# Two expert-gated low-rank linear layers fused by Strassen-style matrix products

A Trainium2 kernel in raw Bass, and a series of changes to it. Each change is traced through the code, then its result is given.

The kernel first multiplies the two layers' weights block by block in seven Strassen-style products, each operand split into a high and a low float32r part, and then applies the result to pairs of 128-token tiles. In each pair the tensor engine gathers wide block sums in PSUM banks 0 to 3 and narrow tails in banks 4 and 5, adding low-rank terms by `lora` and gated terms by `mixed`. The scalar engine rounds operands and copies some sums out, the vector engine makes the low parts, the gates and the remaining sums, Pool builds constants, and the sync queue loads tokens and stores rows. Pairs 0, 1 and the last are written out separately, with a loop over the pairs between them. Explicit semaphores, counted per pair once the pairs begin, order the hand-overs between engines.

## The inputs

The reference program's inputs, by name, type and shape:

~~~text
x: float32 [32, 64, 1024]
itok_B_0_7: int32 [32]
L0_cond_W: float32 [1024, 1024]
L0_cond_Wr: float32 [8, 1024]
L0_cond_A: float32 [8, 16, 1024]
L0_cond_B: float32 [8, 1024, 16]
L0_ffn_W: float32 [1024, 1024]
L0_ffn_b: float32 [1024]
L0_ffn_A: float32 [4, 8, 1024]
L0_ffn_Bm: float32 [4, 1024, 8]
L0_ffn_Wr: float32 [4, 1024]
~~~

## The kernel

This version passes the check below. Parts that the changes do not touch are left out, as marked.

~~~python
import concourse.bass as bass
from concourse import mybir
from contextlib import ExitStack
def adaln_ffn_kernel(nc, part_2, part_1, part_3, part_4, tokens, gate_proj, mix_rows, language, out):
    F32 = mybir.dt.float32
    F32R = mybir.dt.float32r
    I32 = mybir.dt.int32
    U32 = mybir.dt.uint32
    ALU = mybir.AluOpType
    ACT = mybir.ActivationFunctionType
    AX = mybir.AxisListType
    P = 128
    BANK = 512
    D = out.shape[1]
    KC = D // P
    HALF = KC // 2
    TILES = out.shape[0] // P
    PAIRS = TILES // 2
    E1 = 8
    ER1 = gate_proj.shape[2] - E1
    R1 = ER1 // E1
    E2 = 4
    MIX = mix_rows.shape[0]
    ER2 = (MIX - 2) // 3
    R2 = ER2 // E2
    SMALL2 = E2 + ER2
    LANG_BIAS = 5.0
    HB = part_4.shape[2]
    HZ = D // 2
    HSEC = HB - HZ
    ROWS_A = HALF * P
    MCOLS = 2 * HB
    WIDE = 354
    HTAIL = HB - WIDE
    ZT = HZ - WIDE
    GH = (ER1 + E1) // 2
    NARROW = GH + HTAIL
    GATE_AT = WIDE - GH
    SEC_AT = GH + ZT
    STORED = 3 * P
    CUT = (0, 2 * P, HB)
    WARM_UP = 8
    STEPS_F = 7 * HALF
    RING = 6
    Q_P2, Q_P1, Q_P5, Q_P3, Q_P6, Q_P7, Q_P4 = range(7)
    C22, C11, C12, C21 = range(4)
    B11, B22, B21 = range(3)
    T1, T2, T3, T4 = range(4)
    S2, S1, S3, S4 = range(4)
    S_MADE = {S2: 2, S1: 2, S3: 3, S4: 4}
    S_NO_FIRST = {S2: 1, S1: 2, S3: 3, S4: 4}
    S_NO = {S2: 1, S3: 2, S1: 3, S4: 4}
    BANK_A, BANK_B, BANK_C, BANK_D, BANK_T, BANK_U, BANK_WARM = 3, 0, 1, 2, 4, 7, 7
    BANK_NA, BANK_NB, BANK_NC = 6, 7, 4
    FIRST_BANK = (0, 0, 1, 1)
    SECOND_BANK = (2, 3, 6, 7)
    RT_BANK = 4
    ctx = ExitStack()
    with ctx:
        def sb(name, shape, dt=F32):
            return ctx.enter_context(nc.sbuf_tensor(name, shape, dt))
        def sem(name):
            return ctx.enter_context(nc.semaphore(name))
# ... lines 64 to 68 left out
        with nc.sbuf_tensor("c_plain", [P, 4, HALF, HB], F32) as c_plain:
# ... lines 70 to 73 left out
        ident = sb("ident", [P, P])
        lang_i = sb("lang_i", [P, TILES], I32)
        lang_f = sb("lang_f", [P, TILES])
        expert_no = sb("expert_no", [P, E1])
        lang_bias = sb("lang_bias", [P, TILES, E1])
        logits = sb("logits", [P, 2, E1])
        top = sb("top", [P, 2, E1])
# ... lines 81 to 93 left out
        vt = sb("vt", [MIX, 2, P], F32R)
        rows = sb("rows", [P, 2, D])
        with nc.sbuf_tensor("bt_high", [P, KC, P], F32R) as bt_high, \
                nc.sbuf_tensor("bt_low", [P, KC, P], F32R) as bt_low:
            pass
        stage = sb("stage", [P, 2, D])
        IN_W = ROWS_A + P + HB
        with nc.sbuf_tensor("in_1", [P, HALF, IN_W], F32) as in_1, \
                nc.sbuf_tensor("in_2", [P, HALF, IN_W], F32) as in_2, \
                nc.sbuf_tensor("in_3", [P, HALF, 2 * ROWS_A + HB], F32) as in_3, \
                nc.sbuf_tensor("in_4", [P, HALF, HB], F32) as in_4, \
                nc.sbuf_tensor("a_sum", [P, HALF, ROWS_A], F32) as a_sum, \
                nc.sbuf_tensor("a_high", [P, RING, ROWS_A], F32R) as a_high, \
                nc.sbuf_tensor("a_low", [P, RING, ROWS_A], F32R) as a_low, \
                nc.sbuf_tensor("b_high", [P, RING, HB], F32R) as b_high, \
                nc.sbuf_tensor("b_low", [P, RING, HB], F32R) as b_low:
# ... lines 110 to 114 left out
        def block_pair(n, name, highs, lows):
            highs[n] = sb(name + "_high", [P, HALF, WIDE], F32R)
            lows[n] = sb(name + "_low", [P, HALF, WIDE], F32R)
        block_pair(B22, "c22", cw_high, cw_low)
        block_pair(T2, "t2", t_high, t_low)
# ... lines 120 to 125 left out
        vt_plain = sb("vt_plain", [ER2, 2, P])
        sb("unused", [P, HALF * (2 * IN_W + 2 * ROWS_A + HB) - 4 * KC * P - 6 * HALF * WIDE - 4 * HALF * P
                      - 2 * (ER1 + P + ER2 + 2 * HSEC + P)])
        block_pair(B11, "c11", cw_high, cw_low)
# ... lines 130 to 135 left out
        sums = ctx.enter_context(nc.psum_tensor("sums", [P, 8, BANK], F32))
# ... lines 137 to 149 left out
        A_OF = {Q_P2: a12, Q_P1: a11, Q_P5: s1, Q_P3: s4, Q_P6: s2, Q_P7: s3, Q_P4: a22}
        B_OF = {Q_P2: b21, Q_P1: b11, Q_P5: t1, Q_P3: b22, Q_P6: t2, Q_P7: t3, Q_P4: t4}
        LOW_RANK = {Q_P2: HALF, Q_P1: 0, Q_P5: 0, Q_P3: HALF}
# ... lines 153 to 162 left out
        TN_ORDER = (T1, T3, T2, T4)
# ... lines 164 to 273 left out
        v_turned = sem("v_turned")
        v_rounded = sem("v_rounded")
        vt_ready = sem("vt_ready")
        tails_done = sem("tails_done")
        a_done = sem("a_done")
        b_done = sem("b_done")
        c_done = sem("c_done")
        d_done = sem("d_done")
        tails_out = sem("tails_out")
        a_out = sem("a_out")
        b_out = sem("b_out")
        c_out = sem("c_out")
        d_out = sem("d_out")
        stored = [sem("stored_0"), sem("stored_1")]
        stored_a = sem("stored_a")
        ones_made = sem("ones_made")
        s_first = stage[:, :, :].rearrange("p t (h k c) -> p (t h) k c", h=2, c=P)
        def as_f32(t):
            return t.bitcast(F32)
        def bank(n, a=0, b=WIDE):
            return sums[:, n, a:b]
        def narrow_bank(n):
            return sums[:, n, 0:NARROW]
        def tails(a, b):
            return sums[:, BANK_T:BANK_T + 2, 0:2 * NARROW].rearrange("p t (h c) -> p t h c", h=2)[:, :, :, a:b]
        def tail_of_tile(t, a, b):
            return sums[:, BANK_T + t, 0:2 * NARROW].rearrange("p (h c) -> p h c", h=2)[:, :, a:b]
        def z_of(t, a, b):
            return t.rearrange("p (h c) -> p h c", h=2)[:, :, a:b]
        rows_tail = rows[:, :, :].rearrange("p t (h c) -> p t h c", h=2)[:, :, :, WIDE:HZ]
        def wide_at(h):
            return slice(h * HZ, h * HZ + WIDE)
        def row_tile(dt):
            at = (dt + 2) % HALF * P
            return slice(at, at + P)
        def of_step(n):
            return n // HALF, n % HALF
        def row_sums(dt, p, a=0, b=None):
            b = CUT[p + 1] - CUT[p] if b is None else b
            if p == 0:
                return sums[:, FIRST_BANK[dt], dt % 2 * CUT[1] + a:dt % 2 * CUT[1] + b]
            return sums[:, SECOND_BANK[dt], a:b]
        def rt_sums(p, a=0, b=None):
            b = CUT[p + 1] - CUT[p] if b is None else b
            return sums[:, RT_BANK + p, a:b]
        def two_tiles(lower, p):
            if p == 0:
                return sums[:, FIRST_BANK[2 * lower], :].rearrange("p (t c) -> p t c", t=2)
            n = SECOND_BANK[2 * lower]
            return sums[:, n:n + 2, 0:HB - CUT[1]]
        def two_rows(c, lower, p):
            return c_plain[:, c, 2 * lower:2 * lower + 2, CUT[p]:CUT[p + 1]]
        def wide_of(c):
            return c_plain[:, c, :, 0:WIDE]
        def tail_of(c):
            return c_plain[:, c, :, WIDE:HB]
        def tail_part(t, c):
            h = HALF if c in (C21, C22) else 0
            return t[:, h:h + HALF, 1 if c in (C12, C22) else 0, GH:NARROW]
        def narrow_of(c):
            return c_plain[:, c, :, GATE_AT:HB]
        def ut_plain_at(partitions, c, n):
            h, c = divmod(c, P // 2)
            return narrow[partitions, :, h, c:c + n]
        def ut_plain_half(h):
            return narrow[:, :, h, 0:P // 2]
        def half_of(t, h):
            return t[:, :, h * P // 2:(h + 1) * P // 2]
        def stored_at(h):
            return slice(h * HZ, h * HZ + STORED)
        def sync_program(sp):
            sp.dma_start(in_2[:, 0, 2 * P:ROWS_A], part_2[0, :, 2 * P:ROWS_A]).then_inc(here_2_first[0], 16)
# ... lines 346 to 357 left out
            for odd in range(2):
                sp.dma_start(rows[:, odd, :], tokens[odd]).then_inc(x_here[odd], 16)
            def load_pair(j):
                sp.wait_ge(s_made, 4 * j)
                for odd in range(2):
                    sp.wait_ge(x_split[odd], j)
                    sp.dma_start(stage[:, odd, :], tokens[2 * j + odd]).then_inc(x_here[odd], 16)
            def store(j):
                sp.wait_ge(tails_out, j + 1)
                sp.wait_ge(a_out, j + 1)
                sp.wait_ge(c_out, j + 1)
                sp.dma_start(out[bass.ds(2 * j * P, P), :], rows[:, 0, :]).then_inc(stored[0], 16)
                sp.wait_ge(b_out, j + 1)
                sp.wait_ge(d_out, j + 1)
                sp.dma_start(out[bass.ds((2 * j + 1) * P, P), :], rows[:, 1, :]).then_inc(stored[1], 16)
            def store_last(j):
                def block_out(t, h):
                    at = stored_at(h)
                    return sp.dma_start(out[(2 * j + t) * P:(2 * j + t + 1) * P, at], rows[:, t, at])
                def tail_out(t):
                    return sp.dma_start(z_of(out[(2 * j + t) * P:(2 * j + t + 1) * P, :], STORED, HZ),
                                        z_of(rows[:, t, :], STORED, HZ))
                sp.wait_ge(tails_out, j + 1)
                tail_out(0).then_inc(stored[0], 16)
                tail_out(1).then_inc(stored[1], 16)
                sp.wait_ge(d_out, j + 1)
                block_out(1, 1).then_inc(stored[1], 16)
                sp.wait_ge(b_out, j + 1)
                block_out(1, 0).then_inc(stored[1], 16)
                sp.wait_ge(c_out, j + 1)
                block_out(0, 1).then_inc(stored[0], 16)
            sp.wait_ge(s_split, 4)
            load_pair(1)
            sp.wait_ge(cw_split, 3)
            sp.wait_ge(t_split, 4)
            for c in (C11, C12, C22, C21):
                k = HALF if c in (C21, C22) else 0
                a = GH if c in (C12, C22) else 0
                sp.dma_start(c_plain[:, c, :, GATE_AT:WIDE], gate_proj[:, k:k + HALF, a:a + GH])\
                    .then_inc(gate_again, 16)
            with sp.Fori(0, PAIRS - 2) as j:
                load_pair(j + 2)
                store(j)
            store(PAIRS - 2)
            store_last(PAIRS - 1)
        def gpsimd_program(pool):
            nc.gpsimd.memset(ident[:, :], 0.0).then_inc(ident_made, 1)
# ... lines 405 to 407 left out
            nc.gpsimd.iota(expert_no[:, :], pattern=[[1, E1]], base=0, channel_multiplier=0,
                           allow_small_or_imprecise_dtypes=True).then_inc(expert_made, 1)
            nc.gpsimd.memset(mix_is_low[:, :], 0.0).then_inc(mask_made, 1)
            pool.wait_ge(mask_made, 1)
# ... lines 412 to 423 left out
        def scalar_program(act):
# ... lines 425 to 428 left out
            def copy(out_, in_):
                return nc.scalar.activation(out_, in_, ACT.Copy)
# ... lines 431 to 437 left out
            def round_step(n):
# ... lines 439 to 441 left out
                if q == Q_P2:
                    act.wait_ge(here_2[k], 16)
                elif q == Q_P1:
                    act.wait_ge(here_1[k], 16)
                elif q == Q_P5:
                    act.wait_ge(f_s1, k + 1)
                    act.wait_ge(f_t1, k + 1)
                elif q == Q_P3:
                    act.wait_ge(f_s4, k + 1)
                    act.wait_ge(here_4[k], 16)
                elif q == Q_P6:
                    act.wait_ge(f_s2, k + 1)
                    act.wait_ge(f_t2, k + 1)
                elif q == Q_P7:
                    act.wait_ge(f_s3, k + 1)
                    act.wait_ge(f_t3, k + 1)
                else:
                    act.wait_ge(f_t4, k + 1)
                ins = copy(a_high[:, n % RING, :], A_OF[q][:, k, :])
# ... lines 461 to 467 left out
            def copy_out(q, c):
                for lower in range(2):
                    act.wait_ge(lower_done if lower else upper_done, q + 1)
                    for p in range(2):
                        copy(two_rows(c, lower, p), two_tiles(lower, p)).then_inc(copied_out, 1)
            def round_x(j, odd, x=stage):
                act.wait_ge(x_here[odd], 16 * j + 16)
                copy(st_high[:, odd, :, :].rearrange("p k c -> p (k c)"), x[:, odd, :]).then_inc(x_rounded[odd], 1)
            def round_s(j, n, plain=s_plain):
                act.wait_ge(s_made, 4 * j + S_MADE[n])
                copy(s_high[:, n, :, :], plain[:, n, :, :]).then_inc(s_rounded, 1)
            def round_tail(c):
                copy(tail_part(ct_high, c), tail_of(c)).then_inc(ct_rounded, 1)
            def round_block(n, c):
                copy(cw_high[n][:, :, :], wide_of(c)).then_inc(cw_rounded, 1)
            def round_t(n, c):
                copy(t_high[n][:, :, :], wide_of(c)).then_inc(t_rounded, 1)
# ... lines 485 to 517 left out
            round_step(20)
            round_x(0, 0, rows)
            round_x(0, 1, rows)
            for n in range(21, 23):
                round_step(n)
# ... lines 523 to 548 left out
            def round_tn(n, made):
                act.wait_ge(made, 1)
                copy(tn_high[n], narrow_of(C12 if n == T3 else C11)).then_inc(tn_rounded, 1)
            def round_next(j, n, done):
                act.wait_ge(done, j)
                round_s(j, n)
            def pair(j, first=False, second=False, last=False):
# ... lines 556 to 563 left out
                if steady:
                    act.wait_ge(tails_out, j)
                    act.wait_ge(p1n_done, j - 1)
                    copy(narrow[:, 1, 0, :], narrow_bank(BANK_NA)).then_inc(r1n_read, 1)
# ... lines 568 to 574 left out
                if not first:
                    act.wait_ge(stored[1], 16 * j)
                act.wait_ge(p1_done, j + 1)
                copy(rows[:, 1, wide_at(0)], bank(BANK_A)).then_inc(r1_read, 1)
                if first:
                    act.wait_ge(t4_made, 1)
# ... lines 581 to 590 left out
                if steady and not last:
                    copy(half_of(ut_high, 1), ut_plain_half(1)).then_inc(ut_high_ready, 1)
                else:
                    copy(ut_high[:, :, :], ut_psum).then_inc(ut_high_ready, 1)
                if second:
# ... lines 596 to 606 left out
                copy(vt[2 * ER2:3 * ER2, :, :], vt_plain[0:ER2, :, :])
                copy(vt[0:ER2, :, :], vt_plain[0:ER2, :, :]).then_inc(v_rounded, 1)
                if not first and not last:
                    round_next(j + 1, S3, p7_done)
                if not steady:
                    if not first:
                        act.wait_ge(stored[0], 16 * j)
                    act.wait_ge(tails_done, j + 1)
                    copy(rows_tail, tails(GH, SEC_AT)).then_inc(tails_out, 1)
                if not last:
                    act.wait_ge(p4_done, j + 1)
                    round_x(j + 1, 1)
                if not first:
                    act.wait_ge(stored[0], 16 * j)
                act.wait_ge(a_done, j + 1)
                copy(rows[:, 0, wide_at(0)], bank(BANK_A)).then_inc(a_out, 1)
                if first:
                    round_next(j + 1, S2, p6_done)
                    round_next(j + 1, S3, p7_done)
                if not last:
                    round_next(j + 1, S1, p5_done)
            pair(0, first=True)
            pair(1, second=True)
            with act.Fori(2, PAIRS - 1) as j:
                pair(j)
            pair(PAIRS - 1, last=True)
            act.wait_ge(a_out, PAIRS)
            act.wait_ge(tails_out, PAIRS)
            act.dma_start(out[(TILES - 2) * P:(TILES - 1) * P, stored_at(0)], rows[:, 0, stored_at(0)])\
                .then_inc(stored_a, 16)
        def vector_program(dve):
            dve.wait_ge(ident_made, 2)
            nc.vector.tensor_scalar(vt[3 * ER2:MIX, :, :], ident[3 * ER2:MIX, :].unsqueeze(1).to_broadcast([2, 2, P]),
                                    0.0, 1.0, ALU.mult, ALU.add).then_inc(ones_made, 1)
            def low_part(dst, src, high):
                return nc.vector.tensor_tensor(dst, src, as_f32(high), ALU.subtract)
            def minus(dst, a, b):
                return nc.vector.tensor_tensor(dst, a, b, ALU.subtract)
            dve.wait_ge(here_2_first[1], 16)
            nc.vector.tensor_copy(b_high[:, 0, 0:CUT[1]], b21[:, 0, 0:CUT[1]]).then_inc(first_b_high, 1)
            dve.wait_ge(first_high, 1)
            low_part(a_low[:, 0, 2 * P:ROWS_A], a12[:, 0, 2 * P:ROWS_A], a_high[:, 0, 2 * P:ROWS_A])\
                .then_inc(first_low, 1)
            dve.wait_ge(first_b_high, 1)
            low_part(b_low[:, 0, 0:CUT[1]], b21[:, 0, 0:CUT[1]], b_high[:, 0, 0:CUT[1]]).then_inc(first_low, 1)
# ... lines 652 to 657 left out
            def split_step(n):
                q, k = of_step(n)
                dve.wait_ge(op_a_high, n)
                low_part(a_low[:, n % RING, :], A_OF[q][:, k, :], a_high[:, n % RING, :])
                if q in (Q_P2, Q_P1):
                    c = LOW_RANK[q] + k
                    low_part(bt_low[:, c, :], low_rank_in[q][:, k, :], bt_high[:, c, :])
                dve.wait_ge(op_b_high, n - 1)
                low_part(b_low[:, n % RING, :], B_OF[q][:, k, :], b_high[:, n % RING, :]).then_inc(op_split, 1)
# ... lines 667 to 672 left out
            def make_s1_t1(k):
                dve.wait_ge(here_3[k], 16)
                nc.vector.tensor_tensor(s1[:, k, :], a21[:, k, :], a22[:, k, :], ALU.add).then_inc(f_s1, 1)
                minus(t1[:, k, :], b12[:, k, :], b11[:, k, :]).then_inc(f_t1, 1)
            def make_s2(k):
                dve.wait_ge(f_s1, k + 1)
                minus(s2[:, k, :], s1[:, k, :], a11[:, k, :]).then_inc(f_s2, 1)
            def make_s4(k, n=1):
                dve.wait_ge(f_s2, k + n)
                minus(s4[:, k:k + n, :], a12[:, k:k + n, :], s2[:, k:k + n, :]).then_inc(f_s4, n)
            def make_t2(k, n=1):
                for i in range(k, k + n):
                    dve.wait_ge(here_4[i], 16)
                dve.wait_ge(f_t1, k + n)
                minus(t2[:, k:k + n, :], b22[:, k:k + n, :], t1[:, k:k + n, :]).then_inc(f_t2, n)
            def make_s3():
                dve.wait_ge(f_s1, HALF)
                minus(s3, a11, a21).then_inc(f_s3, HALF)
            def make_t3():
                dve.wait_ge(f_t1, HALF)
                minus(t3, b22, b12).then_inc(f_t3, HALF)
            def make_t4():
                dve.wait_ge(f_t2, HALF)
                minus(t4, b21, t2).then_inc(f_t4, HALF)
            def add_out(q, c, lower, onto):
                if lower:
                    dve.wait_ge(stepped, (q + 1) * HALF)
                else:
                    dve.wait_ge(upper_done, q + 1)
                for p in range(2):
                    nc.vector.tensor_tensor(two_rows(c, lower, p), two_tiles(lower, p), two_rows(onto, lower, p),
                                            ALU.add).then_inc(added_out, 1)
            def split_x(j, odd, x=stage):
                dve.wait_ge(x_rounded[odd], j + 1)
                low_part(st_low[:, odd, :, :].rearrange("p k c -> p (k c)"), x[:, odd, :],
                         st_high[:, odd, :, :].rearrange("p k c -> p (k c)")).then_inc(x_split[odd], 1)
            def split_s(j, n, plain=s_plain, no=S_NO):
                dve.wait_ge(s_rounded, 4 * j + no[n])
                low_part(s_low[:, n, :, :], plain[:, n, :, :], s_high[:, n, :, :]).then_inc(s_split, 1)
            TAIL_ORDER = (C11, C12, C22, C21)
            def add_s(j, n, plain, x=stage):
                def block_of(odd, h):
                    return x[:, odd, h * HALF * P:(h + 1) * HALF * P]
                def s_of(n):
                    return plain[:, n, :, :].rearrange("p k c -> p (k c)")
                if n == S1:
# ... lines 719 to 722 left out
                    nc.vector.tensor_tensor(s_of(S1), block_of(1, 0), block_of(1, 1), ALU.add).then_inc(s1_made, 1)
                elif n == S2:
                    dve.wait_ge(s1_made, j + 1)
                    minus(s_of(S2), s_of(S1), block_of(0, 0)).then_inc(s_made, 2)
                elif n == S3:
                    minus(s_of(S3), block_of(0, 0), block_of(1, 0)).then_inc(s_made, 1)
                else:
                    dve.wait_ge(s_made, 4 * j + 2)
                    minus(s_of(S4), block_of(0, 1), s_of(S2)).then_inc(s_made, 1)
            MADE = (S1, S2, S3, S4)
            def split_tail(c):
                dve.wait_ge(ct_rounded, TAIL_ORDER.index(c) + 1)
                low_part(tail_part(ct_low, c), tail_of(c), tail_part(ct_high, c)).then_inc(ct_split, 1)
            def split_block(n, c):
                dve.wait_ge(cw_rounded, n + 1)
                low_part(cw_low[n][:, :, :], wide_of(c), cw_high[n][:, :, :]).then_inc(cw_split, 1)
            def split_t(n, c):
                dve.wait_ge(t_rounded, n + 1)
                low_part(t_low[n][:, :, :], wide_of(c), t_high[n][:, :, :]).then_inc(t_split, 1)
            def make_t(dst, a, b, made):
                minus(wide_of(dst), wide_of(a), wide_of(b)).then_inc(made, 1)
# ... lines 744 to 781 left out
            split_step(14)
            dve.wait_ge(copied_out, 4 * (Q_P1 + 1))
            nc.vector.tensor_tensor(c_plain[:, C11, :, :], c_plain[:, C11, :, :], c_plain[:, C21, :, :], ALU.add)\
                .then_inc(c11_made, 1)
            dve.wait_ge(c11_made, 1)
            add_identity(C11).then_inc(c11_made, 1)
            dve.wait_ge(mix_high, 1)
            dve.wait_ge(mask_made, 4)
            nc.vector.tensor_scalar(mix_in, mix_in, mix_is_low[0:MIX, 0:1], None, ALU.mult).then_inc(mix_masked, 1)
            dve.wait_ge(mix_masked, 1)
            nc.vector.scalar_tensor_tensor(out=mix[:, :], in0=as_f32(mix[:, :]), scalar=mix_sign[0:MIX, 0:1],
                                           in1=mix_in, op0=ALU.mult, op1=ALU.add).then_inc(mix_split, 1)
            split_step(15)
            make_t3()
            dve.wait_ge(lang_made, 1)
            dve.wait_ge(expert_made, 1)
            nc.vector.tensor_tensor(lang_bias[:, :, :], lang_f[:, :].unsqueeze(2).to_broadcast([P, TILES, E1]),
                                    expert_no[:, :].unsqueeze(1).to_broadcast([P, TILES, E1]),
                                    ALU.is_equal).then_inc(lang_matched, 1)
            split_tail(C11)
            split_step(16)
            make_t4()
            for n in range(17, 20):
                split_step(n)
            dve.wait_ge(copied_out, 4 * (Q_P5 + 1))
            add_identity(C22).then_inc(ident_added, 1)
            dve.wait_ge(stepped, (Q_P3 + 1) * HALF)
            for n in MADE:
                add_s(0, n, s_first, rows)
            dve.wait_ge(c0_rounded, 2)
            low_part(c0_low[:, 1, 0:CUT[1]], rt_sums(0), c0_high[:, 1, 0:CUT[1]])
            low_part(c0_low[:, 1, CUT[1]:HB], rt_sums(1), c0_high[:, 1, CUT[1]:HB]).then_inc(c0_split, 1)
            split_step(20)
            split_x(0, 0, rows)
            split_x(0, 1, rows)
            split_step(21)
            split_step(22)
# ... lines 819 to 849 left out
            def make_tn(dst, a, b, made):
                minus(narrow_of(dst), narrow_of(a), narrow_of(b)).then_inc(made, 1)
            def split_tn(n):
                dve.wait_ge(tn_rounded, TN_ORDER.index(n) + 1)
                low_part(tn_low[n], narrow_of(C12 if n == T3 else C11), tn_high[n]).then_inc(tn_split, 1)
            def add_sums(dst, n, onto):
                return nc.vector.tensor_tensor(dst, n, onto, ALU.add)
            STEPS = 10
            BLOCK = 32
# ... lines 859 to 867 left out
            def pair(j, first=False, second=False, last=False):
# ... lines 869 to 872 left out
                def link(ins):
                    step[0] += 1
                    ins.then_inc(vec, 1)
                    dve.wait_ge(vec, base + step[0])
                def next_s(n):
                    if not last:
                        add_s(j + 1, n, s_plain)
# ... lines 880 to 941 left out
                HE = E1 // 2
                for t in range(2):
                    proj = narrow[:, t, :, 0:HE * R1] if steady else tail_of_tile(t, 0, HE * R1)
                    ins = nc.vector.scalar_tensor_tensor(
                        out=u[:, t, :].rearrange("p (h e r) -> p h e r", h=2, e=HE),
# ... lines 947 to 954 left out
                def add_u3():
                    if not first:
                        dve.wait_ge(stored[1], 16 * j)
                    dve.wait_ge(p7_done, j + 1)
                    add_sums(rows[:, 1, wide_at(1)], bank(BANK_B), rows[:, 1, wide_at(0)]).then_inc(u3_read, 1)
                def add_r22():
                    dve.wait_ge(u3_read, j + 1)
                    dve.wait_ge(p5_done, j + 1)
                    add_sums(rows[:, 1, wide_at(1)], bank(BANK_C), rows[:, 1, wide_at(1)]).then_inc(r22_read, 1)
                if not first:
                    dve.wait_ge(stored[0], 16 * j)
                dve.wait_ge(r1_read, j + 1)
                dve.wait_ge(p6_done, j + 1)
                add_sums(rows[:, 0, wide_at(1)], bank(BANK_B), rows[:, 1, wide_at(0)]).then_inc(u2_read, 1)
                if turning:
                    turn_u(j)
# ... lines 971 to 973 left out
                if turning:
                    low_part(half_of(ut_low, 1), ut_plain_half(1), half_of(ut_high, 1)).then_inc(ut_low_ready, 1)
                else:
                    low_part(ut_low[:, :, :], ut_psum, ut_high[:, :, :]).then_inc(ut_low_ready, 1)
                if turning:
# ... lines 979 to 992 left out
                if steady:
                    link(add_sums(sec_halves, tails(SEC_AT, NARROW), narrow[:, :, :, SEC_AT:NARROW]))
                else:
                    link(nc.vector.tensor_copy(sec_halves, tails(SEC_AT, NARROW)))
                nc.vector.tensor_reduce(neg_max[:, :], sec[:, :, 0:E2], AX.X, ALU.max,
# ... lines 998 to 1033 left out
                if steady:
                    dve.wait_ge(tails_done, j + 1)
                    add_sums(rows_tail, tails(GH, SEC_AT), narrow[:, :, :, GH:SEC_AT]).then_inc(tails_out, 1)
                if second:
                    split_s(j + 1, S3)
                if first:
                    next_s(S3)
                    next_s(S4)
                dve.wait_ge(r22_read, j + 1)
                dve.wait_ge(d_done, j + 1)
                add_sums(rows[:, 1, wide_at(1)], bank(BANK_D), rows[:, 1, wide_at(1)]).then_inc(d_out, 1)
                dve.wait_ge(b_done, j + 1)
                add_sums(rows[:, 1, wide_at(0)], bank(BANK_B), rows[:, 1, wide_at(0)]).then_inc(b_out, 1)
                if turning:
                    split_s(j + 1, S3)
                if not last:
                    split_x(j + 1, 1)
                if first:
                    split_s(j + 1, S2)
                    split_s(j + 1, S3)
                dve.wait_ge(c_done, j + 1)
                add_sums(rows[:, 0, wide_at(1)], bank(BANK_C), rows[:, 0, wide_at(1)]).then_inc(c_out, 1)
                assert step[0] == STEPS, step
            pair(0, first=True)
            pair(1, second=True)
            with dve.Fori(2, PAIRS - 1) as j:
                pair(j)
            pair(PAIRS - 1, last=True)
        def tensor_program(pe):
            def mm(out_, lhs, rhs, start=False, stop=False):
                return nc.tensor.matmul(out_, lhs, rhs, start=start, stop=stop, skip_group_check=True)
            def pe_loop(start, end):
                return nc.Fori(start, end, engines=(mybir.EngineType.PE,), hint_back_edge=True)
            HH, HL, LH = range(3)
            ones = nc.const_aps.tensor(1.0, [P, BANK], mybir.dt.bfloat16)
            for n in range(WARM_UP):
                w = BANK if n < WARM_UP - 1 else BANK // 2
                last = mm(bank(BANK_WARM, 0, w), ones[:, 0:P], ones[:, 0:w], start=True, stop=True)
            last.then_inc(warm, 1)
            BEGINS = (Q_P2, Q_P1, Q_P6)
            RT_BEGINS = (Q_P2, Q_P1)
# ... lines 1075 to 1080 left out
            def tiles_product(n, lower, p):
                for kind in (HH, HL, LH):
                    for dt in (2 * lower, 2 * lower + 1):
                        last = rows_product(n, dt, p, kind)
                return last
# ... lines 1086 to 1133 left out
            for n in range(2, STEPS_F):
                q, k = of_step(n)
                pe.wait_ge(op_split, n + 1)
                for lower in range(2):
# ... lines 1138 to 1143 left out
                    if k == HALF - 1:
                        if not lower:
                            last.then_inc(upper_done, 1)
                        elif q in LOW_RANK:
                            last.then_inc(lower_done, 1)
                if q in LOW_RANK:
                    if k == 0 and q in (Q_P1, Q_P5):
                        pe.wait_ge(*((rt_read, 1) if q == Q_P1 else (c0_added, 2)))
                    last = low_rank_product(n)
                last.then_inc(stepped, 1)
# ... lines 1154 to 1172 left out
            def of_x(n, odd, h, b_high, b_low, fresh):
                return wide(n, st_high, st_low, (odd, h * HALF), b_high, b_low, fresh)
            def of_s(n, s, b_high, b_low, fresh):
                return wide(n, s_high, s_low, (s, 0), b_high, b_low, fresh)
# ... lines 1177 to 1184 left out
            def narrow_of_x(n, odd, h, b_high, b_low, fresh):
                return narrow_product(n, st_high, st_low, (odd, h * HALF), b_high, b_low, fresh)
            def narrow_of_s(n, s, b_high, b_low, fresh):
                return narrow_product(n, s_high, s_low, (s, 0), b_high, b_low, fresh)
            def lora(n, t, h, fresh=False):
                for i, (lhs, rhs) in enumerate(((ut_high, c0_high), (ut_high, c0_low), (ut_low, c0_high))):
                    last = mm(bank(n), lhs[:, t, :], rhs[:, h, 0:WIDE], start=fresh and i == 0)
                return last
            def lora_tail(t, fresh):
                for i, (lhs, rhs) in enumerate(((ut_high, c0_high), (ut_high, c0_low), (ut_low, c0_high))):
                    last = mm(tail_of_tile(t, GH, NARROW), lhs[:, t, :], rhs[:, :, WIDE:HB], start=fresh and i == 0)
                return last
            def mixed(n, t, h):
                return mm(bank(n), vt[:, t, :], mix[:, wide_at(h)])
            def mixed_tails(j):
                pe.wait_ge(vt_ready, j + 1)
                for t in range(2):
                    last = mm(tail_of_tile(t, GH, SEC_AT), vt[:, t, :], z_of(mix[:, :], WIDE, HZ))
                last.then_inc(tails_done, 1)
            def product_5(j, first=False):
                if first:
                    pe.wait_ge(t_split, T1 + 1)
                pe.wait_ge(s_split, 4 * j + (S_NO_FIRST if first else S_NO)[S1])
                if not first:
                    pe.wait_ge(c_out, j)
                of_s(BANK_C, S1, t_high[T1], t_low[T1], True).then_inc(p5_done, 1)
            def narrow_products(j):
# ... lines 1212 to 1219 left out
                narrow_of_s(BANK_NB, S3, tn_high[T3], tn_low[T3], False).then_inc(p7n_done, 1)
                pe.wait_ge(tails_out, j)
                pe.wait_ge(s_split, 4 * j + S_NO[S1])
                narrow_of_s(BANK_NC, S1, tn_high[T1], tn_low[T1], True).then_inc(p5n_done, 1)
# ... lines 1224 to 1228 left out
            def product_3(j):
                pe.wait_ge(s_split, 4 * j + 4)
                pe.wait_ge(r22_read, j + 1)
                of_s(BANK_C, S4, cw_high[B22], cw_low[B22], False).then_inc(p3_done, 1)
            def pair(j, first=False, second=False, last=False):
                steady = not first and not second
                turning = steady and not last
                s_no = S_NO_FIRST if first else S_NO
                if steady:
                    narrow_products(j)
                elif first:
                    pe.wait_ge(x_split[0], 1)
                    pe.wait_ge(ct_split, 2)
# ... lines 1242 to 1246 left out
                    tail(1, range(HALF, KC)).then_inc(narrow_ready, 1)
                else:
                    pe.wait_ge(tails_out, j)
                    pe.wait_ge(x_split[0], j + 1)
                    tail(0, range(KC))
                    pe.wait_ge(x_split[1], j + 1)
                    tail(1, range(KC)).then_inc(narrow_ready, 1)
                if first:
                    pe.wait_ge(added_out, 12)
                    pe.wait_ge(cw_split, B11 + 1)
                else:
                    pe.wait_ge(a_out, j)
                of_x(BANK_A, 0, 0, cw_high[B11], cw_low[B11], True).then_inc(p1_done, 1)
                if first:
                    pe.wait_ge(t_split, T2 + 1)
                pe.wait_ge(s_split, 4 * j + s_no[S2])
                if not first:
                    pe.wait_ge(b_out, j)
                of_s(BANK_B, S2, t_high[T2], t_low[T2], True).then_inc(p6_done, 1)
                if first:
                    product_5(j, first=True)
                def turn_u():
                    pe.wait_ge(u_ready, j + 1)
                    for t in range(2):
                        last = nc.tensor.transpose(ut_psum[:, t, :], u[:, t, :], ident[:, :])
                    last.then_inc(u_turned, 1)
                def small_y():
                    pe.wait_ge(ut_low_ready, j + 1)
                    for t in range(2):
                        last = lora_tail(t, steady)
                    last.then_inc(y_small_ready, 1)
# ... lines 1278 to 1280 left out
                if first:
                    pe.wait_ge(cw_split, B21 + 1)
                of_x(BANK_A, 0, 1, cw_high[B21], cw_low[B21], False).then_inc(p2_done, 1)
                if last:
                    turn_u()
                if not steady:
                    small_y()
                if first:
                    pe.wait_ge(t_split, T3 + 1)
                pe.wait_ge(s_split, 4 * j + s_no[S3])
                pe.wait_ge(u2_read, j + 1)
                of_s(BANK_B, S3, t_high[T3], t_low[T3], False).then_inc(p7_done, 1)
                if turning:
                    product_5(j)
                if steady:
                    small_y()
                lora(BANK_A, 0, 0)
                if second or last:
                    product_5(j)
                if not first:
                    pe.wait_ge(d_out, j)
                lora(BANK_D, 1, 1, fresh=True)
                if first:
                    pe.wait_ge(t_split, T4 + 1)
                pe.wait_ge(u3_read, j + 1)
                of_x(BANK_B, 1, 1, t_high[T4], t_low[T4], False).then_inc(p4_done, 1)
                if turning:
                    lora(BANK_B, 1, 0)
                    product_3(j)
                    mixed_tails(j)
                elif last:
                    mixed_tails(j)
                    lora(BANK_B, 1, 0)
                else:
                    lora(BANK_B, 1, 0)
                    mixed_tails(j)
                mixed(BANK_A, 0, 0).then_inc(a_done, 1)
                mixed(BANK_D, 1, 1).then_inc(d_done, 1)
                mixed(BANK_B, 1, 0).then_inc(b_done, 1)
                if not turning:
                    product_3(j)
                lora(BANK_C, 0, 1)
                mixed(BANK_C, 0, 1).then_inc(c_done, 1)
            pair(0, first=True)
            pair(1, second=True)
            with pe_loop(2, PAIRS - 1) as j:
                pair(j)
            pair(PAIRS - 1, last=True)
        sync_program(nc.sync)
        gpsimd_program(nc.gpsimd)
        scalar_program(nc.scalar)
        vector_program(nc.vector)
        tensor_program(nc.tensor)
        def last_stores(sp):
            sp.wait_ge(stored_a, 16)
            sp.wait_ge(stored[0], 16 * (PAIRS + 1))
            sp.wait_ge(stored[1], 16 * (PAIRS + 2))
        last_stores(nc.sync)
def kernel(**inputs):
    import numpy as np
    import concourse.bacc as bacc
    from concourse.bass_utils import run_bass_kernel_spmd
    P = 128
    x = np.asarray(inputs["x"])
    batch, seq, D = x.shape
    KC = D // P
    H = D // 2
    tokens = batch * seq
    tiles = tokens // P
    W, Wr, A, B = (np.asarray(inputs["L0_cond_" + n]) for n in ("W", "Wr", "A", "B"))
    Wf, bf, Af, Bm, Wrf = (np.asarray(inputs["L0_ffn_" + n]) for n in ("W", "b", "A", "Bm", "Wr"))
    z, sec = Wf.T, np.concatenate([Wrf, Af.reshape(-1, D)], axis=0).T
    cut = sec.shape[1] // 2
    half_1 = np.concatenate([z[:, :H], sec[:, :cut]], axis=1)
    half_2 = np.concatenate([z[:, H:], sec[:, cut:]], axis=1)
    b_t = B.transpose(1, 0, 2).reshape(D, -1)
    def chunks(*parts):
        return np.concatenate(parts, axis=1).reshape(H // P, P, -1)
    def turned(block):
        return np.roll(block, 2 * P, axis=1)
    part_1 = chunks(turned(W[:H, :H]), half_1[:H], b_t[:H])
    part_2 = chunks(turned(W[H:, :H]), half_1[H:], b_t[H:])
    part_3 = chunks(turned(W[:H, H:]), turned(W[H:, H:]), half_2[:H])
    part_4 = chunks(half_2[H:])
    x_t = x.reshape(tiles, P, KC, P).transpose(0, 3, 2, 1).reshape(tiles, P, D)
    experts = len(Wr) // 2
    gate_rows = [r for e in (0, experts) for r in (A[e:e + experts].reshape(-1, D), Wr[e:e + experts])]
    gate_proj = np.concatenate(gate_rows, axis=0).T.reshape(KC, P, -1).transpose(1, 0, 2)
    bm_t = Bm.transpose(0, 2, 1).reshape(-1, D)
    mix_rows = np.concatenate([bm_t, bm_t, bm_t, bf[None], bf[None]], axis=0)
    language = np.repeat(np.asarray(inputs["itok_B_0_7"]), seq).reshape(tiles, P).T
    arrays = dict(part_2=part_2, part_1=part_1, part_3=part_3, part_4=part_4, tokens=x_t, gate_proj=gate_proj,
                  mix_rows=mix_rows, language=language)
    arrays = {n: np.ascontiguousarray(a) for n, a in arrays.items()}
    nc = bacc.Bacc("TRN2", target_bir_lowering=False, num_devices=1, dynamic_dma_scratch_size=2048)
    args = [nc.dram_tensor(n, a.shape, mybir.dt.from_np(a.dtype), kind="ExternalInput").ap()
            for n, a in arrays.items()]
    out = nc.dram_tensor("out", (tokens, D), mybir.dt.float32, kind="ExternalOutput").ap()
    adaln_ffn_kernel(nc, *args, out)
    r = run_bass_kernel_spmd(nc, [arrays], core_ids=[0])
    return r.results[0]["out"].reshape(batch, seq, D)
~~~

## The check

Each version is built for the chip and then run in the instruction-level simulator with its race detector on. The run must end, and the outputs must be finite and agree with the reference within bounds. A version can fail by a data race (a PSUM bank conflict among them), a semaphore race, a deadlock, NaN or inf, wrong values, a read of memory that it has not written, or a refusal by the build. The simulator fills memory that was never written with NaN and refuses most reads of bytes that still belong to an earlier tile.

## Change 1, to the kernel above

~~~diff
--- before.py
+++ after.py
@@ -38,6 +38,7 @@
     GATE_AT = WIDE - GH
     SEC_AT = GH + ZT
     STORED = 3 * P
+    A_CUT = 192
     CUT = (0, 2 * P, HB)
     WARM_UP = 8
     STEPS_F = 7 * HALF
@@ -286,6 +287,7 @@
         d_out = sem("d_out")
         stored = [sem("stored_0"), sem("stored_1")]
         stored_a = sem("stored_a")
+        a_rest_out = sem("a_rest_out")
         ones_made = sem("ones_made")
         s_first = stage[:, :, :].rearrange("p t (h k c) -> p (t h) k c", h=2, c=P)
         def as_f32(t):
@@ -386,6 +388,9 @@
                 block_out(1, 0).then_inc(stored[1], 16)
                 sp.wait_ge(c_out, j + 1)
                 block_out(0, 1).then_inc(stored[0], 16)
+                sp.wait_ge(a_rest_out, 1)
+                sp.dma_start(out[2 * j * P:(2 * j + 1) * P, A_CUT:STORED], rows[:, 0, A_CUT:STORED])\
+                    .then_inc(stored[0], 16)
             sp.wait_ge(s_split, 4)
             load_pair(1)
             sp.wait_ge(cw_split, 3)
@@ -619,7 +624,10 @@
                 if not first:
                     act.wait_ge(stored[0], 16 * j)
                 act.wait_ge(a_done, j + 1)
-                copy(rows[:, 0, wide_at(0)], bank(BANK_A)).then_inc(a_out, 1)
+                if last:
+                    copy(rows[:, 0, 0:A_CUT], bank(BANK_A, 0, A_CUT)).then_inc(a_out, 1)
+                else:
+                    copy(rows[:, 0, wide_at(0)], bank(BANK_A)).then_inc(a_out, 1)
                 if first:
                     round_next(j + 1, S2, p6_done)
                     round_next(j + 1, S3, p7_done)
@@ -631,9 +639,7 @@
                 pair(j)
             pair(PAIRS - 1, last=True)
             act.wait_ge(a_out, PAIRS)
-            act.wait_ge(tails_out, PAIRS)
-            act.dma_start(out[(TILES - 2) * P:(TILES - 1) * P, stored_at(0)], rows[:, 0, stored_at(0)])\
-                .then_inc(stored_a, 16)
+            act.dma_start(out[(TILES - 2) * P:(TILES - 1) * P, 0:A_CUT], rows[:, 0, 0:A_CUT]).then_inc(stored_a, 16)
         def vector_program(dve):
             dve.wait_ge(ident_made, 2)
             nc.vector.tensor_scalar(vt[3 * ER2:MIX, :, :], ident[3 * ER2:MIX, :].unsqueeze(1).to_broadcast([2, 2, P]),
@@ -794,7 +800,6 @@
             split_step(15)
             make_t3()
             dve.wait_ge(lang_made, 1)
-            dve.wait_ge(expert_made, 1)
             nc.vector.tensor_tensor(lang_bias[:, :, :], lang_f[:, :].unsqueeze(2).to_broadcast([P, TILES, E1]),
                                     expert_no[:, :].unsqueeze(1).to_broadcast([P, TILES, E1]),
                                     ALU.is_equal).then_inc(lang_matched, 1)
@@ -1053,6 +1058,9 @@
                     split_s(j + 1, S3)
                 dve.wait_ge(c_done, j + 1)
                 add_sums(rows[:, 0, wide_at(1)], bank(BANK_C), rows[:, 0, wide_at(1)]).then_inc(c_out, 1)
+                if last:
+                    dve.wait_ge(a_done, j + 1)
+                    nc.vector.tensor_copy(rows[:, 0, A_CUT:WIDE], bank(BANK_A, A_CUT, WIDE)).then_inc(a_rest_out, 1)
                 assert step[0] == STEPS, step
             pair(0, first=True)
             pair(1, second=True)
@@ -1294,7 +1302,8 @@
                     product_5(j)
                 if steady:
                     small_y()
-                lora(BANK_A, 0, 0)
+                if not last:
+                    lora(BANK_A, 0, 0)
                 if second or last:
                     product_5(j)
                 if not first:
@@ -1308,19 +1317,20 @@
                     lora(BANK_B, 1, 0)
                     product_3(j)
                     mixed_tails(j)
-                elif last:
-                    mixed_tails(j)
-                    lora(BANK_B, 1, 0)
                 else:
                     lora(BANK_B, 1, 0)
                     mixed_tails(j)
-                mixed(BANK_A, 0, 0).then_inc(a_done, 1)
+                if not last:
+                    mixed(BANK_A, 0, 0).then_inc(a_done, 1)
                 mixed(BANK_D, 1, 1).then_inc(d_done, 1)
                 mixed(BANK_B, 1, 0).then_inc(b_done, 1)
                 if not turning:
                     product_3(j)
                 lora(BANK_C, 0, 1)
                 mixed(BANK_C, 0, 1).then_inc(c_done, 1)
+                if last:
+                    lora(BANK_A, 0, 0)
+                    mixed(BANK_A, 0, 0).then_inc(a_done, 1)
             pair(0, first=True)
             pair(1, second=True)
             with pe_loop(2, PAIRS - 1) as j:
@@ -1333,7 +1343,7 @@
         tensor_program(nc.tensor)
         def last_stores(sp):
             sp.wait_ge(stored_a, 16)
-            sp.wait_ge(stored[0], 16 * (PAIRS + 1))
+            sp.wait_ge(stored[0], 16 * (PAIRS + 2))
             sp.wait_ge(stored[1], 16 * (PAIRS + 2))
         last_stores(nc.sync)
 def kernel(**inputs):
~~~

The last pair finishes BANK_A after BANK_C and splits its evacuation at A_CUT between the scalar and vector engines and its store between the scalar and sync queues; the change also drops the waits on expert_made and the final tails_out. Two things are to be checked: whether expert_no is written before lang_bias is computed, and whether both copies of BANK_A follow its last matmul and may read that bank without ordering between them.

On the Pool queue the iota into `expert_no` stands directly before `nc.gpsimd.memset(mix_is_low[:, :], 0.0).then_inc(mask_made, 1)`. Each Pool core runs its instructions in order, and an instruction completes only when all eight cores are done. The vector program passes `dve.wait_ge(mask_made, 4)` before it reads `mix_is_low`, and the `lang_bias` comparison comes later still, after `make_t3()`. `expert_no` is therefore written in time.

BANK_A is bank 3. In the last pair `mixed(BANK_A, 0, 0).then_inc(a_done, 1)` ends its sum, and both copies wait for `a_done` at PAIRS, so both follow the last matmul. The scalar copy reads columns 0 to 191 and the vector copy columns 192 to 353, each on all 128 partitions.

That one increment releases both. The scalar copy raises `a_out`, awaited by the scalar engine itself; the vector copy raises `a_rest_out`, awaited by the sync queue. Neither copy waits for the other. The Trainium skill, "PSUM — Partial Sum Buffer", forbids two engines in one bank and quadrant at once, reads of disjoint columns included, so the two reads of bank 3 race.

Verdict: it fails with a data race.

Result: the version failed with a data race.

~~~text
PsumBankConflict: PSUM bank conflict (core 0): Activation READ(sums) and the earlier DVE READ(sums) both use PSUM bank 3, partitions 0-31, and nothing orders them: the earlier instruction is DVE instruction #594 and engine Activation is only synchronized with DVE instructions through #589. Two engines may not access one 2048-byte PSUM bank within the same 32-partition quadrant at the same time, reads included and whether or not their bytes overlap (here partitions 0-127 on DVE and 0-127 on Activation): the bank is one single-ported RAM per partition and the hardware does not arbitrate. On trn2 the NEFF runs to completion and NRT reports TRAINIUM_NC_ERROR_TYPE_PSUM_COLLISION (NRT_EXEC_COMPLETED_WITH_ERR, code 1004), a colliding read can return corrupted data and a colliding Activation or DVE write is mostly dropped; measured for every pairing of a PE write, an Activation read or write and a DVE read or write in one block, clean across quadrants and across banks. Order the two with a semaphore wait, or put them on different banks. (neuron-cc's scheduler fences such pairs, in a pass concourse does not run; Tile serializes the accesses to each PSUM bank.)
[cut]
~~~

## Change 2, to the kernel above

~~~diff
--- before.py
+++ after.py
@@ -1308,9 +1308,6 @@
                     lora(BANK_B, 1, 0)
                     product_3(j)
                     mixed_tails(j)
-                elif last:
-                    mixed_tails(j)
-                    lora(BANK_B, 1, 0)
                 else:
                     lora(BANK_B, 1, 0)
                     mixed_tails(j)
@@ -1321,6 +1318,9 @@
                     product_3(j)
                 lora(BANK_C, 0, 1)
                 mixed(BANK_C, 0, 1).then_inc(c_done, 1)
+                if last:
+                    lora(BANK_A, 0, 0)
+                    mixed(BANK_A, 0, 0).then_inc(a_done, 1)
             pair(0, first=True)
             pair(1, second=True)
             with pe_loop(2, PAIRS - 1) as j:
~~~

In the last pair, lora and mixed calls on BANK_A are added after c_done, and lora(BANK_B, 1, 0) now precedes mixed_tails. Two things are to be checked: whether BANK_A receives its lora and mixed terms exactly once in the last pair, and whether a_done reaches PAIRS only after the last matmul into BANK_A that the copy into rows must see.

`lora(BANK_A, 0, 0)` after `small_y()` and `mixed(BANK_A, 0, 0).then_inc(a_done, 1)` still run in every pair, and the new `if last:` block issues both again. None of these matmuls sets `start`, so they accumulate: six low-rank and two mixed matmuls enter bank 3 where three and one belong. Both terms are doubled there, which is a fault in the values.

Pairs 0 to PAIRS - 2 raise `a_done` once each, so the first mixed call of the last pair already brings it to PAIRS. That satisfies `act.wait_ge(a_done, j + 1)`, and `copy(rows[:, 0, wide_at(0)], bank(BANK_A))` reads bank 3.

Meanwhile the tensor engine works through banks 2, 0 and 1 and then begins the second `lora` into bank 3. The waits on that stretch are `s_split` and `r22_read`, both raised by the vector engine. The copy raises `a_out`, which the tensor engine awaits only in a following pair, and none follows. The scalar read and the tensor write of bank 3 are unordered, a data race. It is met during the run, before any values are compared.

Verdict: it fails with a data race.

Result: the version failed with a data race.

~~~text
PsumBankConflict: PSUM bank conflict (core 0): Activation READ(sums) and the earlier PE WRITE(sums) both use PSUM bank 3, partitions 0-31, and nothing orders them: the earlier instruction is PE instruction #2247 and engine Activation is only synchronized with PE instructions through #2228. Two engines may not access one 2048-byte PSUM bank within the same 32-partition quadrant at the same time, reads included and whether or not their bytes overlap (here partitions 0-127 on PE and 0-127 on Activation): the bank is one single-ported RAM per partition and the hardware does not arbitrate. On trn2 the NEFF runs to completion and NRT reports TRAINIUM_NC_ERROR_TYPE_PSUM_COLLISION (NRT_EXEC_COMPLETED_WITH_ERR, code 1004), a colliding read can return corrupted data and a colliding Activation or DVE write is mostly dropped; measured for every pairing of a PE write, an Activation read or write and a DVE read or write in one block, clean across quadrants and across banks. Order the two with a semaphore wait, or put them on different banks. (neuron-cc's scheduler fences such pairs, in a pass concourse does not run; Tile serializes the accesses to each PSUM bank.)
[cut]
~~~

## Change 3, to the kernel above

~~~diff
--- before.py
+++ after.py
@@ -1294,7 +1294,8 @@
                     product_5(j)
                 if steady:
                     small_y()
-                lora(BANK_A, 0, 0)
+                if not last:
+                    lora(BANK_A, 0, 0)
                 if second or last:
                     product_5(j)
                 if not first:
@@ -1314,13 +1315,17 @@
                 else:
                     lora(BANK_B, 1, 0)
                     mixed_tails(j)
-                mixed(BANK_A, 0, 0).then_inc(a_done, 1)
+                if not last:
+                    mixed(BANK_A, 0, 0).then_inc(a_done, 1)
                 mixed(BANK_D, 1, 1).then_inc(d_done, 1)
                 mixed(BANK_B, 1, 0).then_inc(b_done, 1)
                 if not turning:
                     product_3(j)
                 lora(BANK_C, 0, 1)
                 mixed(BANK_C, 0, 1).then_inc(c_done, 1)
+                if last:
+                    lora(BANK_A, 0, 0)
+                    mixed(BANK_A, 0, 0).then_inc(a_done, 1)
             pair(0, first=True)
             pair(1, second=True)
             with pe_loop(2, PAIRS - 1) as j:
~~~

In the last pair, the lora and mixed calls on BANK_A move from their earlier places to the end, after c_done is signalled. Two things are to be checked: whether BANK_A still holds its partial sum, with ut_high and ut_low intact, when the moved lora runs, and whether no wait before the moved a_done increment depends on a_out of that pair.

Bank 3, BANK_A, is opened by `of_x(BANK_A, 0, 0, cw_high[B11], cw_low[B11], True)` and extended by the B21 product with False. The printed products after that go to banks 0, 1 and 2 and the tails to banks 4 and 5; a start such as `lora(BANK_D, 1, 1, fresh=True)` clears written bits in its own bank alone. The moved `lora` therefore adds to an intact partial sum. It reads `ut_high[:, 0, :]` and `ut_low[:, 0, :]`, as `lora(BANK_C, 0, 1)` does just before it; `small_y()` has waited for `ut_low_ready`, and no later pair refills them.

From the old place to the new one the tensor engine waits for `s_split` at 4j + 3 and 4j + 4, for `c_out` and `d_out` at j, and for `u3_read`, `vt_ready` and `r22_read` at j + 1. None is `a_out`, and no printed wait of the vector engine names `a_done` or `a_out`. The scalar engine's copy behind `a_done` is its last instruction in that pair, so the scalar engine withholds nothing while it waits.

PAIRS - 1 earlier pairs and the moved call bring `a_done` to PAIRS. Matmuls complete in program order (the Trainium skill, "TensorE: Matmul & The Clock Gate"), so the copy sees the whole sum.

Verdict: it passes the check.

Result: the version passed the check.

## Change 4, on top of change 3

~~~diff
--- before.py
+++ after.py
@@ -794,7 +794,6 @@
             split_step(15)
             make_t3()
             dve.wait_ge(lang_made, 1)
-            dve.wait_ge(expert_made, 1)
             nc.vector.tensor_tensor(lang_bias[:, :, :], lang_f[:, :].unsqueeze(2).to_broadcast([P, TILES, E1]),
                                     expert_no[:, :].unsqueeze(1).to_broadcast([P, TILES, E1]),
                                     ALU.is_equal).then_inc(lang_matched, 1)
@@ -1309,9 +1308,6 @@
                     lora(BANK_B, 1, 0)
                     product_3(j)
                     mixed_tails(j)
-                elif last:
-                    mixed_tails(j)
-                    lora(BANK_B, 1, 0)
                 else:
                     lora(BANK_B, 1, 0)
                     mixed_tails(j)
~~~

The vector engine's wait on expert_made before the lang_bias comparison is removed, and in the last pair lora(BANK_B, 1, 0) is issued before mixed_tails. Two things are to be checked: whether the remaining waits order the iota into expert_no before the comparison reads it, and whether BANK_B and the tail banks are ready for their matmuls in the new order.

The iota into `expert_no` is followed on the Pool queue by `nc.gpsimd.memset(mix_is_low[:, :], 0.0).then_inc(mask_made, 1)`. By the Trainium skill, "GPSIMD Engine Reference", a core starts an instruction after finishing its share of the one before, and completion needs all eight cores; the memset's completion thus implies the iota's. `dve.wait_ge(mask_made, 4)` guards the vector read of `mix_is_low`, so it covers that memset, and it stands ahead of the `lang_bias` comparison. The order survives.

`lora(BANK_B, 1, 0)` writes bank 0 and has no wait of its own. Ahead of it `pe.wait_ge(u3_read, j + 1)` has seen the vector read of bank 0 finish, and `small_y()` has waited for `ut_low_ready`. The next reader of bank 0 waits for `b_done`, raised by the later `mixed(BANK_B, 1, 0)`.

`mixed_tails(j)` keeps `pe.wait_ge(vt_ready, j + 1)` directly before its matmuls into banks 4 and 5, and the mixed calls still follow it. The three moved matmuls touch neither bank and need nothing that `tails_done` releases, so no circle arises.

Verdict: it passes the check.

Result: the version passed the check.
